# A change to a kernel

A Trainium2 kernel in raw Bass. Each change is traced through the code before it is run; then its result is given, and at the end why.

## The inputs

From the reference program:

~~~python
kernel_name = 'mk_macaron_d1_jaxref_r8_69a2a2'
_drawn_inputs = setup_inputs
def setup_inputs(seed: int=0):
    np.random.seed(seed)
    _w = jnp.asarray
    def _L0_attn_setup():
        import jax, jax.numpy as jnp
        import numpy as np
        COSINE_SIM_SCALE = 8.0
        LN_EPS = 1e-05
        HEADS = 8
        def _l2norm(t, eps=1e-12):
            return t * jax.lax.rsqrt(jnp.sum(t * t, axis=-1, keepdims=True) + eps)
        key = jax.random.key(seed)
        k1, k2, k3 = jax.random.split(key, 3)
        b, n, dim = (2, 256, 128)
        inner = 64
        return {'x': jax.random.normal(k1, (b, n, dim), dtype=jnp.float32), 'ln_w': jnp.ones((dim,), dtype=jnp.float32), 'ln_b': jnp.zeros((dim,), dtype=jnp.float32), 'w_qkv': jax.random.normal(k2, (dim, 3 * inner), dtype=jnp.float32) * 0.02, 'w_out': jax.random.normal(k3, (inner, dim), dtype=jnp.float32) * 0.02}
    _L0_attn_in = _L0_attn_setup()
    def _L0_ffn_setup():
        import jax, jax.numpy as jnp
        import numpy as np
        TEMPERATURE = 0.5
        CAPACITY_FACTOR = 1.25
        TOP_K = 1
        key = jax.random.key(seed)
        ks = jax.random.split(key, 5)
        B, S, D, H, E = (4, 256, 128, 256, 8)
        s = 0.02
        return {'x': jax.random.normal(ks[0], (B, S, D), jnp.float32), 'gate_w': jax.random.normal(ks[1], (E, D), jnp.float32) * s, 'gate_b': jnp.zeros((E,), jnp.float32), 'rms_w': jnp.ones((E,), jnp.float32), 'w1': jax.random.normal(ks[2], (E, D, H), jnp.float32) * s, 'b1': jnp.zeros((E, H), jnp.float32), 'w2': jax.random.normal(ks[3], (E, H, D), jnp.float32) * s, 'b2': jnp.zeros((E, D), jnp.float32)}
    _L0_ffn_in = _L0_ffn_setup()
    _d = {'L0_attn_x': _L0_attn_in['x'], 'L0_attn_ln_w': _L0_attn_in['ln_w'], 'L0_attn_ln_b': _L0_attn_in['ln_b'], 'L0_attn_w_qkv': _L0_attn_in['w_qkv'], 'L0_attn_w_out': _L0_attn_in['w_out'], 'L0_ffn_gate_w': _L0_ffn_in['gate_w'], 'L0_ffn_gate_b': _L0_ffn_in['gate_b'], 'L0_ffn_rms_w': _L0_ffn_in['rms_w'], 'L0_ffn_w1': _L0_ffn_in['w1'], 'L0_ffn_b1': _L0_ffn_in['b1'], 'L0_ffn_w2': _L0_ffn_in['w2'], 'L0_ffn_b2': _L0_ffn_in['b2']}
    _x0 = _d['L0_attn_x']
    _d['L0_attn_x'] = jax.random.normal(jax.random.fold_in(jax.random.key(seed), 1), (2, 1024, 128), dtype=_x0.dtype)
    del _x0
    return _d
def setup_inputs(seed=0):
    import zlib
    import numpy as np
    out = dict(_drawn_inputs(seed))
    spreads = {'L0_attn_ln_w': (1.0, 0.6),
     'L0_attn_ln_b': (0.0, 0.8),
     'L0_ffn_gate_b': (0.0, 0.8),
     'L0_ffn_rms_w': (1.0, 0.6),
     'L0_ffn_b1': (0.0, 0.1),
     'L0_ffn_b2': (0.0, 0.1)}
    factors = {'L0_attn_w_qkv': 4.813, 'L0_attn_w_out': 4.617, 'L0_ffn_gate_w': 8.0}
    for name, (base, spread) in spreads.items():
        noise = np.random.default_rng([zlib.crc32(name.encode()), seed]).standard_normal(out[name].shape)
        drawn = base * np.exp(spread * noise) if base else spread * noise
        out[name] = jnp.asarray(drawn.astype(out[name].dtype))
    for name, factor in factors.items():
        out[name] = (out[name] * factor).astype(out[name].dtype)
    return out
~~~

## The kernel

This version passes the check below. Parts that the changes do not touch are left out, as marked.

~~~python
from contextlib import ExitStack
import concourse.bass as bass
import numpy as np
from concourse import mybir
from concourse.alu_op_type import AluOpType as ALU
P = 128
BATCH, SEQ, DIM = 2, 1024, 128
TOKENS = BATCH * SEQ
TILES = TOKENS // P
GROUP_TILES = 4
GROUP = GROUP_TILES * P
GROUPS = TOKENS // GROUP
# ... lines 13 to 15 left out
PART = CHUNKS * P // WEIGHT_PARTS
WARM_UP = 12
LAG = 3
RING = 4
VECTOR_ROUNDS = ((1, 2, 5, 7, 11, 13, 15), (1, 3, 6, 7, 12, 13, 15))
HEADS, HEAD_DIM = 8, 8
INNER = HEADS * HEAD_DIM
QUADS = 2
ROW = 32
SPREAD = ROW // QUADS
BLOCKS = GROUP // ROW
SCALE = 8.0
# ... lines 28 to 36 stand in the diff
AT = dict(ln_stats=(0, 1), ln_aggregate=3, ln_normalise=(5, 7), ln_transpose=9, ln_copy=9, residual=(0, 1),
          gate_product=3, gate_logits=4, gate_shift=9, gate_tanh=11, gate_weight=12, att_stats=(3, 4),
          att_aggregate=6, att_normalise=(9, 11), att_transpose=14, att_copy=13, att_qkv=15, qk_squares=0,
          qk_copy=1, qk_sums=0, qk_guesses=1, qk_high=10, qk_transpose=12, q_copy=12, k_copy=12)
AT_ZERO = dict(AT, ln_stats=(2, 3), ln_aggregate=4, gate_logits=5)
AT_THIRD = dict(AT, ln_normalise=(6, 7), att_normalise=(10, 11), gate_shift=11, gate_tanh=12, gate_weight=13)
AT_LAST = dict(AT, ln_aggregate=5, ln_copy=7, residual=(0, 0), gate_product=5, gate_shift=11, gate_tanh=12,
               gate_weight=13, att_stats=(3, 4), att_normalise=(8, 9), att_transpose=12, att_copy=12, att_qkv=13,
               qk_copy=1, qk_guesses=1, qk_high=8, qk_transpose=11, q_copy=11, first_scores=12)
AT_FIRST = dict(AT, gate_product=8, gate_logits=8, gate_shift=12, gate_tanh=13, gate_weight=14)
BANK_H, BANK_Y, BANK_LN, BANK_YT, BANK_GATE = 0, 4, 5, 5, 7
BANK_YT_LAST = 6
BANK_QT, BANK_KT = 6, 7
FIRST_BANKS = BANK_LN, BANK_QT
# ... lines 51 to 53 left out
def score_items(q_group):
    full = [[(kt, 0, GROUP, 0)] for kt in range(GROUP_TILES * q_group)]
    d = GROUP_TILES * q_group
    diagonal = [[(d, 0, 512, 0)], [(d + 1, 128, 384, 0), (d + 3, 384, 128, 384)], [(d + 2, 256, 256, 0)]]
    return full + diagonal
def build(nc, x, ln_w, ln_b, w_qkv, w_out, gate_w, gate_b, rms_w, w1, b1, w2, b2, out):
# ... lines 60 to 66 left out
    with ctx:
        def sb(name, shape, dt=f32):
            return ctx.enter_context(nc.sbuf_tensor(name, shape, dt))
        def sem(name):
            return ctx.enter_context(nc.semaphore(name))
# ... lines 72 to 115 left out
        newton = sb("newton", [P, GROUP_TILES, 2 * HEADS])
        qk_raw = sb("qk_raw", [P, GROUP_TILES, 2 * INNER])
        qkn = sb("qkn", [P, 2, GROUP_TILES * HEADS, HEAD_DIM])
        q_stack = sb("q_stack", [P, GROUP_TILES * HEADS, ROW], f16)
        k_stack = sb("k_stack", [P, GROUP_TILES * HEADS, ROW], f16)
# ... lines 121 to 127 stand in the diff
        o_feat = sb("o_feat", [P, GROUP])
        ps = ctx.enter_context(nc.psum_tensor("ps", [P, 8, GROUP], f32))
        x_in = [sem(f"x_in{g}") for g in range(GROUPS)]
        small_in, b2_in, rows_in, wqkv_in, wout_in = (sem(n) for n in ("small_in", "b2_in", "rows_in", "wqkv_in", "wout_in"))
        w1_in = [sem(f"w1_in{k}") for k in range(WEIGHT_PARTS)]
# ... lines 133 to 140 left out
        bn_done, mv_done, var_done, rstd_done, xn_done, ln_t, xf_done = (
            [sem(f"{n}_{kind}") for kind in ("ffn", "att")]
            for n in ("bn_done", "mv_done", "var_done", "rstd_done", "xn_done", "ln_t", "xf_done"))
# ... lines 144 to 149 left out
        y_evac, y_t, resid = sem("y_evac"), sem("y_t"), sem("resid")
        qkv_mm, qkv_copied, sq_done, seed_done, newton_done, qkn_done, hi16_done, stack_done, stack_t, qT_done, kT_done = (
            sem(n) for n in ("qkv_mm", "qkv_copied", "sq_done", "seed_done", "newton_done", "qkn_done", "hi16_done",
                             "stack_done", "stack_t", "qT_done", "kT_done"))
        scores_done, exp_done, mask_done, pv_done = (sem(n) for n in ("scores_done", "exp_done", "mask_done", "pv_done"))
        v_zero = sem("v_zero")
        o_copied, rden_done, o_scaled_done, o_ready = sem("o_copied"), sem("rden_done"), sem("o_scaled_done"), sem("o_ready")
# ... lines 157 to 181 stand in the diff
                (q1 + 12, "q_stack", LAST), (q2 + 1, "k_stack", LAST),
                (q2 + 4, "project", (1, 0)), (q2 + 5, "project", (1, 1)),
                (q3 + 1, "project", (2, 0)), (q3 + 2, "project", (2, 1)), (q3 + 5, "ffn_ln", 0),
# ... lines 185 to 201 stand in the diff
            return v_ones[:, tiles, 4 * quad:4 * quad + 4, v_part(quad)]
        def vector_rounds(layer, c):
            return c in VECTOR_ROUNDS[layer]
        def rounded_until(layer, F, c):
            first, second = (len(chunks) for chunks in VECTOR_ROUNDS)
            here = sum(i <= c for i in VECTOR_ROUNDS[layer])
            return first * F + here if layer == 0 else second * F + (first - second) * GROUPS + here
        def ffn_groups(eng, layer, group):
            group(0)
            if layer == 0:
                for g in range(1, GROUPS - 1):
                    group(g)
            else:
                with eng.Fori(1, GROUPS - 1) as g:
                    group(g)
            group(GROUPS - 1)
# ... lines 218 to 221 left out
        def v_columns(qkv, quad):
            at = 2 * INNER + INNER // QUADS * quad
            return qkv[:, :, at:at + INNER // QUADS].rearrange("p t (h d) -> p t h d", h=4)
        def zero_fill(eng, tiles, done):
            eng.memset(v_ones[:, tiles, 0:4, HEAD_DIM + 1:ROW], 0.0).then_inc(done, 1)
            eng.memset(v_ones[:, tiles, 4:8, 0:SPREAD], 0.0).then_inc(done, 1)
            eng.memset(v_ones[:, tiles, 4:8, SPREAD + HEAD_DIM + 1:ROW], 0.0).then_inc(done, 1)
# ... lines 229 to 253 left out
        def low_features(eng, g):
            part = ds(g * GROUP, GROUP)
            eng.tensor_tensor(xT_lo[:, part], xf[:, FFN, :], xT_hi[:, part].bitcast(f32), ALU.subtract).then_inc(xT_ready, 1)
        def unit_vectors(eng, p):
            if p < LAST:
                eng.wait_ge(qkv_copied, p + 1)
            else:
                eng.wait_ge(job_emptied, job_number["qkv", 1] + 1)
# ... lines 262 to 282 left out
        def _(sp):
# ... lines 284 to 315 left out
            for g in range(GROUPS):
                for tiles in (halves if g == LAST else (range(GROUP_TILES),)):
                    t0, t1 = 4 * g + tiles[0], 4 * g + tiles[-1] + 1
                    sp.wait_ge(resid, GROUP_TILES * GROUPS + t1)
                    sp.dma_start(out_d[:, t0:t1, :], x_sb[:, t0:t1, :]).then_inc(out_stored, 16)
            sp.wait_ge(out_stored, 16 * (GROUPS + 1))
        @block.tensor
        def _(pe):
            def ln_transpose(kind, n, others):
# ... lines 325 to 327 left out
                pe.wait_ge(xf_done[kind], n)
                pe.wait_ge(xf_done[1 - kind], others)
                for i in range(GROUP_TILES):
                    if at_start:
                        pe.wait_ge(xn_done[kind], i + 1)
                    bank = FIRST_BANKS[i // 2] if at_start else BANK_LN
# ... lines 334 to 337 left out
            def gate_product(F):
                pe.wait_ge(xf_done[FFN], F + 1)
# ... lines 340 to 344 left out
            def up(layer, F, c, g):
# ... lines 346 to 348 left out
                bank = ps[:, BANK_H + c % RING, :]
# ... lines 350 to 365 left out
                pe.matmul(bank, w1_hi[:, w], xT_lo[:, cols_g], start=False, stop=True).then_inc(up_done, 1)
# ... lines 367 to 382 left out
            def y_transposes(F, bank=BANK_YT, ln_groups=GROUPS, att_groups=LAST):
                pe.wait_ge(y_evac, F + 1)
                if bank == BANK_LN:
                    pe.wait_ge(xf_done[FFN], ln_groups)
                    if att_groups:
                        pe.wait_ge(xf_done[ATT], att_groups)
                else:
                    pe.wait_ge(qkv_copied, LAST)
                for i in range(GROUP_TILES):
                    m = pe.transpose(ps[:, bank, P * i:P * i + P], yT[:, P * i:P * i + P], ident[:, :])
                m.then_inc(y_t, 1)
            def ffn_group(layer, g):
                F = GROUPS * layer + g
                last = isinstance(g, int) and g == LAST
                first = isinstance(g, int) and g == 0
                operands = layer == 0
                at = schedule(layer, g)
                for c in range(CHUNKS):
# ... lines 401 to 406 left out
                    if c == 0:
                        if layer or not first:
                            pe.wait_ge(y_evac, F)
                        down(layer, F, 0)
                        if not first:
                            y_transposes(F - 1, ln_groups=F + 1, att_groups=g - 1 if operands else LAST)
                    if layer == 1 and first and c == 3:
                        fill(len(jobs) - 1)
                    if c == at["gate_product"]:
                        if operands and g >= 3:
                            pe.wait_ge(kT_done, g - 2)
                        if operands and g >= 2:
                            pe.wait_ge(qkv_copied, g - 1)
                        if layer == 1 and first:
                            pe.wait_ge(job_emptied, len(jobs))
                        gate_product(F)
                    if operands and last and c == at["first_scores"]:
                        pe.wait_ge(qT_done, 1)
                        pe.wait_ge(kT_done, 1)
                        pe.wait_ge(gelu_done, CHUNKS * GROUPS - 2)
                        scores(0)
                    if c == at["ln_transpose"] and not last:
                        if layer or not first:
                            pe.wait_ge(resid, GROUP_TILES * F)
                        ln_transpose(FFN, F + 1, max(g - 1, 0) if layer == 0 else LAST)
                    if operands and g >= 2 and c == at["qk_transpose"]:
                        stack_transposes(g - 2)
                    if operands and g >= 1 and c == at["att_transpose"]:
                        pe.wait_ge(resid, GROUP_TILES * F)
# ... lines 436 to 442 stand in the diff
            def qkv_products(p):
                if p == 0:
                    pe.wait_ge(wqkv_in, 16)
                pe.wait_ge(xf_done[ATT], p + 1)
                if p == LAST - 1:
                    pe.wait_ge(qT_done, p)
                else:
                    pe.wait_ge(gate_logits_done, p + 2)
                    pe.wait_ge(qT_done, p)
                    pe.wait_ge(kT_done, p)
                for i in range(GROUP_TILES):
                    m = pe.matmul(ps[:, qkv_banks(p)[i // 2], 192 * (i % 2):192 * (i % 2) + 192], xf[:, ATT, P * i:P * i + P],
                                  wqkv_sb[:, :], start=True, stop=True)
                m.then_inc(qkv_mm, 1)
            def transpose_stack(stack, bank):
                dst = ps[:, bank, :].bitcast(f16)
                for quad in range(QUADS):
                    for i in range(GROUP_TILES):
                        src = stack[:, HEADS * i + 4 * quad:HEADS * i + 4 * quad + 4, :].rearrange("p h r -> p (h r)")
                        m = pe.transpose(dst[:, GROUP * quad + P * i:GROUP * quad + P * i + P], src, ident16[:, :])
                return m
            def stack_transposes(p):
                pe.wait_ge(stack_done, 2 * p + 2)
                pe.wait_ge(qkv_copied, p + 1)
                pe.wait_ge(gate_logits_done, p + 3)
                pe.wait_ge(qT_done, p)
# ... lines 469 to 509 stand in the diff
                bank = ps[:, job_bank(n), :]
                if n:
                    pe.wait_ge(job_emptied, n)
                if n == 0 or pair_of_job(n) != pair_of_job(n - 1):
                    pe.wait_ge(o_copied, pair_of_job(n))
                tiles = [slice(P * i, P * i + P) for i in range(GROUP_TILES)]
                if kind in ("q_stack", "k_stack"):
                    pe.wait_ge(stack_done, 2 * arg + 2)
                    m = transpose_stack(q_stack if kind == "q_stack" else k_stack, job_bank(n))
                elif kind in ("ln", "ffn_ln"):
                    norm = ATT if kind == "ln" else FFN
                    pe.wait_ge(xn_done[norm], GROUP_TILES * (LAST + 1 if kind == "ln" else GROUPS + 1))
                    for i, tile in enumerate(tiles):
                        m = pe.transpose(bank[:, tile], xn[:, norm, i, :], ident[:, :])
                elif kind == "qkv":
                    for i in halves[arg]:
                        m = pe.matmul(bank[:, 192 * (i % 2):192 * (i % 2) + 192], xf[:, ATT, tiles[i]], wqkv_sb[:, :],
                                      start=True, stop=True)
                elif kind == "project":
                    pair, half = arg
                    pe.wait_ge(o_ready, pair + 1)
                    for tile in tiles if half is None else [tiles[i] for i in halves[half]]:
                        m = pe.matmul(bank[:, tile], o_feat[:, tile], wout_sb[:, :], start=True, stop=True)
                m.then_inc(job_filled, 1)
            def keep_busy(times):
                for _ in range(times):
                    pe.matmul(ps[:, BANK_H + RING - 1, 0:P], ones[:, :], ones[:, :], start=True, stop=True)
# ... lines 537 to 540 left out
            pe.transpose(ps[:, BANK_GATE, 0:SMALL], small[:, :], ident[0:SMALL, 0:SMALL])
            pe.wait_ge(b2_in, 16)
            pe.matmul(ps[:, BANK_GATE, COL_B2:COL_B2 + 1], b2_sb[:, :], ones[0:EXPERTS, 0:1],
                      start=True, stop=True).then_inc(small_t, 1)
            keep_busy(2)
            ln_transpose(FFN, 0, 0)
            keep_busy(2)
            for c in range(LAG):
                up(0, 0, c, 0)
# ... lines 550 to 584 stand in the diff
                if half == 0:
                    pe.wait_ge(xf_done[FFN], 2 * GROUPS)
                for i in halves[half]:
                    m = pe.transpose(ps[:, bank, P * i:P * i + P], yT[:, P * i:P * i + P], ident[:, :])
                m.then_inc(y_t, 1)
        @block.scalar
        def _(act):
            def ffn_features(layer, F, g):
                act.wait_ge(ln_t[FFN], F + 1 - layer)
                act.wait_ge(xT_ready, F)
                act.wait_ge(gate_mm, F)
                nc.scalar.activation(xf[:, FFN, :], ps[:, BANK_LN, :], ACT.Copy).then_inc(xf_done[FFN], 1)
                act.wait_ge(xf_done[FFN], F + 1)
                nc.scalar.activation(xT_hi[:, ds(g * GROUP, GROUP)], xf[:, FFN, :], ACT.Copy).then_inc(hi_done, 1)
            def affine_features(p):
                act.wait_ge(ln_t[ATT], p + 1)
                act.wait_ge(qkv_mm, p)
                nc.scalar.activation(xf[:, ATT, :], ps[:, BANK_LN, :], ACT.Identity, bias=cols[:, COL_LNB:COL_LNB + 1],
                                     scale=cols[:, COL_LNW:COL_LNW + 1]).then_inc(xf_done[ATT], 1)
            def qkv_halves(p):
                return [(half, ps[:, qkv_banks(p)[half], 0:384].rearrange("p (t c) -> p t c", t=2)) for half in range(2)]
# ... lines 606 to 610 left out
            def copy_qkv(p):
# ... lines 612 to 617 left out
                for half, qkv in qkv_halves(p):
                    for quad in range(QUADS):
                        last = nc.scalar.activation(v_of(slice(4 * p + 2 * half, 4 * p + 2 * half + 2), quad),
                                                    v_columns(qkv, quad), ACT.Copy)
                last.then_inc(qkv_copied, 1)
            def copy_k(p):
                act.wait_ge(stack_t, p + 1)
                nc.scalar.activation(kT[:, :, GROUP * p:GROUP * p + GROUP],
                                     ps[:, BANK_KT, :].bitcast(f16).rearrange("p (a q) -> p a q", a=QUADS),
                                     ACT.Copy).then_inc(kT_done, 1)
# ... lines 628 to 636 left out
            def gelu(layer, F, c):
                n = CHUNKS * F + c
                act.wait_ge(up_done, n + 1)
                slot = c % RING
                bias = cols[:, COL_B1 + c:COL_B1 + c + 1]
                if not (isinstance(n, int) and n < RING):
                    act.wait_ge(split_done, n - RING + 1)
                    act.wait_ge(down_done, n - RING + 1)
                first = nc.scalar.activation(h[:, slot, :], ps[:, BANK_H + slot, :], ACT.Gelu, bias=bias)
                if not vector_rounds(layer, c):
# ... lines 647 to 659 stand in the diff
                if not (isinstance(F, int) and F == 0):
                    act.wait_ge(y_t, F)
                at_end = isinstance(F, int) and F == 2 * GROUPS - 1
                width = GROUP // 2 if at_end else GROUP
                for q0 in range(0, GROUP, width):
                    nc.scalar.activation(yT[:, q0:q0 + width], ps[:, BANK_Y, q0:q0 + width], ACT.Identity,
                                         bias=cols[:, COL_B2:COL_B2 + 1]).then_inc(y_evac, 1)
            def ffn_group(layer, g):
                F = GROUPS * layer + g
                last = isinstance(g, int) and g == GROUPS - 1
                first = isinstance(g, int) and g == 0
                operands = layer == 0
                at = schedule(layer, g)
                for c in range(CHUNKS):
                    if layer == 0 and first and c in (2, 5):
                        weight_hi(2 + c // 5)
                    if operands and last and c == CHUNKS - LAG + 1:
                        nc.scalar.activation(table_use[:, 1:2], ones[:, 0:1], ACT.Exp)
                    if operands and c == CHUNKS - 1 and last:
                        exp_scores(0)
                        exp_scores(1)
# ... lines 681 to 697 left out
                    if c == at["ln_copy"] and not last:
# ... lines 699 to 701 left out
            def weight_hi(k):
                part = slice(PART * k, PART * k + PART)
                act.wait_ge(w2_in[k], 16)
                nc.scalar.activation(w2_hi[:, part], w2_raw[:, part], ACT.Copy).then_inc(w2_hi_ready, 1)
# ... lines 706 to 709 left out
            nc.scalar.activation(xT_hi[:, 0:GROUP // 2], ps[:, BANK_LN, 0:GROUP // 2], ACT.Copy).then_inc(first_half_hi, 1)
            act.wait_ge(ln_t[FFN], 1)
            nc.scalar.activation(xT_hi[:, GROUP // 2:GROUP], ps[:, FIRST_BANKS[1], GROUP // 2:GROUP], ACT.Copy).then_inc(hi_done, 1)
# ... lines 713 to 715 left out
            for half in range(2):
                part = slice(GROUP // 2 * half, GROUP // 2 * half + GROUP // 2)
                copied = nc.scalar.activation(xf[:, FFN, part], ps[:, FIRST_BANKS[half], part], ACT.Copy)
            copied.then_inc(xf_done[FFN], 1)
            gelu(0, 0, 1)
# ... lines 721 to 728 stand in the diff
        @block.vector
        def _(dve):
            def x_tile(g, i):
                return x_sb[:, ds(4 * g + i, 1), :].rearrange("p a d -> p (a d)")
            def stats(kind, g, tiles):
# ... lines 734 to 781 left out
            def split(layer, F, c):
                n = CHUNKS * F + c
                slot = c % RING
# ... lines 785 to 787 left out
                if vector_rounds(layer, c):
                    dve.tensor_copy(h_hi[:, slot, :], h[:, slot, :]).then_inc(h_hi_done, 1)
# ... lines 790 to 817 left out
            def copy_k(p):
                dve.wait_ge(stack_t, p + 1)
                dve.tensor_copy(kT[:, :, GROUP * p:GROUP * p + GROUP],
                                ps[:, BANK_KT, :].bitcast(f16).rearrange("p (a q) -> p a q", a=QUADS)).then_inc(kT_done, 1)
            def copy_qkv(p):
# ... lines 823 to 827 left out
                for half, qkv in enumerate(halves_qkv):
                    for quad in range(QUADS):
                        last = dve.tensor_copy(v_of(slice(4 * p + 2 * half, 4 * p + 2 * half + 2), quad), v_columns(qkv, quad))
                last.then_inc(qkv_copied, 1)
            def own_squares(p):
                if p == LAST:
                    dve.wait_ge(job_emptied, job_number["qkv", 1] + 1)
                else:
                    dve.wait_ge(qkv_copied, p + 1)
                dve.tensor_tensor(sq[:, :, :], qk_raw[:, :, :], qk_raw[:, :, :], ALU.mult).then_inc(sq_done, 2)
            def stacks(p):
                dve.wait_ge(qkn_done, 2 * p + 2)
                if p == LAST:
                    dve.wait_ge(job_filled, job_number["k_stack", p - 1] + 1)
# ... lines 842 to 846 left out
            def copy_q(p):
                dve.wait_ge(stack_t, p + 1)
                dve.tensor_copy(qT[:, :, GROUP * p:GROUP * p + GROUP],
                                ps[:, BANK_QT, :].bitcast(f16).rearrange("p (a q) -> p a q", a=QUADS)).then_inc(qT_done, 1)
            def ffn_group(layer, g):
                F = GROUPS * layer + g
                last = isinstance(g, int) and g == LAST
                first = isinstance(g, int) and g == 0
                operands = layer == 0
                at = schedule(layer, g)
                for c in range(CHUNKS):
                    if c == at["ln_aggregate"] and not last:
                        wait_stats(FFN, F + 1)
# ... lines 860 to 903 left out
                    if layer == 1 and first:
# ... lines 905 to 908 left out
                        if c == 4:
                            dve.wait_ge(job_emptied, len(jobs))
# ... lines 911 to 918 left out
            def first_stats(F):
                stats(FFN, 0, range(GROUP_TILES))
                wait_stats(FFN, F)
                aggregate(FFN)
            def first_halves():
                for half, landed in enumerate((x_in_first, x_in[0])):
                    dve.wait_ge(landed, 16)
                    stats(FFN, 0, halves[half])
                    dve.wait_ge(bn_done[FFN], 2 * half + 2)
                    aggregate(FFN, halves[half])
            def weight_parts(k):
                part = slice(PART * k, PART * k + PART)
                dve.wait_ge(w1_in[k], 16)
                dve.tensor_copy(w1_hi[:, part], w1_raw[:, part]).then_inc(w1_hi_ready, 1)
                dve.wait_ge(w1_hi_ready, k + 1)
# ... lines 934 to 940 stand in the diff
                dve.reciprocal(rden[:, :, :], split_rows[:, :, :, HEAD_DIM]).then_inc(rden_done, 1)
                dve.wait_ge(rden_done, pair + 1)
                if pair == 0:
                    dve.wait_ge(o_zero, 1)
                dve.tensor_tensor(o_scaled[:, :, :].rearrange("p b (q s) -> p b q s", q=QUADS)[:, :, :, 0:HEAD_DIM],
                                  split_rows[:, :, :, 0:HEAD_DIM],
                                  rden[:, :, :].unsqueeze(3).to_broadcast([P, BLOCKS, QUADS, HEAD_DIM]),
                                  ALU.mult).then_inc(o_scaled_done, 1)
                dve.wait_ge(o_scaled_done, pair + 1)
                if pair:
                    dve.wait_ge(job_filled, job_number["project", (pair - 1, 1)] + 1)
                dve.transpose(o_feat[:, :], o_scaled[:, :, :].rearrange("p b r -> p (b r)")).then_inc(o_ready, 1)
            def empty(n):
                _, kind, arg = jobs[n]
                bank = ps[:, job_bank(n), :]
                dve.wait_ge(job_filled, n + 1)
                if kind == "q_stack":
                    dve.tensor_copy(qT[:, :, GROUP * arg:GROUP * arg + GROUP],
                                    bank.bitcast(f16).rearrange("p (a q) -> p a q", a=QUADS)).then_inc(job_emptied, 1)
                elif kind == "k_stack":
                    dve.tensor_copy(kT[:, :, GROUP * arg:GROUP * arg + GROUP], bank.bitcast(f16).rearrange("p (a q) -> p a q", a=QUADS)).then_inc(job_emptied, 1)
                elif kind == "ln":
                    dve.wait_ge(qkv_mm, LAST)
                    dve.tensor_scalar(xf[:, ATT, :], bank, cols[:, COL_LNW:COL_LNW + 1], cols[:, COL_LNB:COL_LNB + 1],
                                      ALU.mult, ALU.add).then_inc(job_emptied, 1)
                elif kind == "qkv":
# ... lines 967 to 970 left out
                    for quad in range(QUADS):
                        last = dve.tensor_copy(v_of(slice(t0, t0 + 2), quad), v_columns(qkv, quad))
                    last.then_inc(job_emptied, 1)
                elif kind == "ffn_ln":
                    dve.wait_ge(gate_mm, GROUPS)
                    dve.tensor_copy(xf[:, FFN, :], bank).then_inc(xf_done[FFN], 1)
                    dve.wait_ge(xf_done[FFN], GROUPS + 1)
                    dve.tensor_copy(xT_hi[:, 0:GROUP], bank).then_inc(job_emptied, 1)
                elif kind == "project":
                    pair, half = arg
                    b, qg, _ = units[QUADS * pair]
                    t0 = SEQ // P * b + GROUP_TILES * qg
                    first, end = (0, GROUP_TILES) if half is None else (halves[half][0], halves[half][1] + 1)
                    xi = x_sb[:, t0 + first:t0 + end, :].rearrange("p t d -> p (t d)")
                    dve.tensor_tensor(xi, bank[:, P * first:P * end], xi, ALU.add).then_inc(job_emptied, 1)
# ... lines 986 to 991 left out
            dve.tensor_copy(cols[:, :], ps[:, BANK_GATE, 0:SMALL + 1]).then_inc(cols_ready, 1)
            for half, rounded in enumerate((first_half_hi, hi_done)):
                part = slice(GROUP // 2 * half, GROUP // 2 * half + GROUP // 2)
# ... lines 995 to 1002 left out
            dve.wait_ge(resid, GROUP_TILES * GROUPS)
# ... lines 1004 to 1008 left out
            for n, (at, kind, arg) in enumerate(jobs[:-1]):
# ... lines 1010 to 1016 left out
                if (kind, arg) == ("project", (0, 1)):
                    stacks(LAST - 1)
                    dve.wait_ge(job_emptied, n + 1)
# ... lines 1020 to 1029 left out
                if kind == "ffn_ln":
                    dve.wait_ge(job_emptied, n + 1)
                    low_features(dve, 0)
            dve.wait_ge(job_emptied, len(jobs) - 1)
# ... lines 1034 to 1039 left out
        def _(pool):
# ... lines 1041 to 1045 left out
            def ln_once(n):
                pool.wait_ge(mv_done[FFN], GROUP_TILES * n + GROUP_TILES)
                add_eps(FFN, mean_var[:, FFN, :, 1])
                pool.wait_ge(var_done[FFN], n + 1)
                pool.wait_ge(xn_done[FFN], GROUP_TILES * n)
                power(rstd[:, FFN, :], var_eps[:, FFN, :]).then_inc(rstd_done[FFN], 1)
# ... lines 1052 to 1061 left out
            def ffn_group(layer, g):
                F = GROUPS * layer + g
                last = isinstance(g, int) and g == LAST
# ... lines 1065 to 1084 left out
            pool.affine_select(ident[:, :], ones[:, :], [[1, P]], ALU.is_equal, 0.0, base=0,
                               channel_multiplier=-1).then_inc(const_ready, 1)
            pool.memset(stack_words(q_stack), 0.0).then_inc(const_self, 1)
            pool.memset(stack_words(k_stack), 0.0).then_inc(const_self, 1)
            pool.memset(wout_sb[:, :], 0.0).then_inc(const_self, 1)
            for quad in range(QUADS):
                one = SPREAD * quad + HEAD_DIM
                pool.memset(v_ones[:, :, 4 * quad:4 * quad + 4, one:one + 1], 1.0).then_inc(const_self, 1)
            zero_fill(pool, slice(TILES // 2, TILES), const_self)
            ln_once(0)
            for k in range(4):
                part = slice(PART * k, PART * k + PART)
                pool.wait_ge(w2_hi_ready, k + 1)
                if k == 0:
                    pool.wait_ge(xn_done[FFN], GROUP_TILES)
                pool.tensor_tensor(w2_lo[:, part], w2_raw[:, part], w2_hi[:, part].bitcast(f32),
                                   ALU.subtract).then_inc(w2_ready, 1)
            ffn_group(0, 0)
            pool.wait_ge(const_ready, 1)
# ... lines 1104 to 1120 stand in the diff
           "L0_ffn_rms_w", "L0_ffn_w1", "L0_ffn_b1", "L0_ffn_w2", "L0_ffn_b2"]
def kernel(**inputs):
    import concourse.bacc as bacc
    from concourse.bass_utils import run_bass_kernel_spmd
    nc = bacc.Bacc("TRN2", target_bir_lowering=False, num_devices=1)
    arrays, args = {}, []
    for name in _INPUTS:
        a = np.ascontiguousarray(inputs[name])
        arrays[f"in_{name}"] = a
        args.append(nc.dram_tensor(f"in_{name}", a.shape, mybir.dt.from_np(a.dtype), kind="ExternalInput").ap())
    out = nc.dram_tensor("out_x", (BATCH, SEQ, DIM), mybir.dt.float32, kind="ExternalOutput").ap()
    build(nc, *args, out)
    return run_bass_kernel_spmd(nc, [arrays], core_ids=[0]).results[0]["out_x"]
~~~

## The check

Each version is built for the chip and then run in the instruction-level simulator with its race detector on. The run must end, and the outputs must be finite and agree with the reference within bounds. A version can fail by a data race, a semaphore race, a deadlock, NaN or inf, wrong values, a read of memory that it has not written, or a refusal by the build. The simulator fills memory that was never written with NaN and refuses most reads of bytes that still belong to an earlier tile.

## Change 1, to the kernel above

~~~diff
--- before.py
+++ after.py
@@ -28,9 +28,10 @@
 LN_EPS = 1e-5
 L2_EPS = 1e-12
 RMS_EPS = float(np.finfo(np.float32).eps)
-S_SETS = 3
-P_SLOTS = 8
-PV_LAG = 3
+SET = 3
+P_SETS = 5
+EARLY_SETS = 3
+PV_LAG, PV_LAG_MASKED = 3, 4
 FFN, ATT = 0, 1
 Q_GROUPS = SEQ // GROUP
 LAST = GROUPS - 1
@@ -121,7 +122,7 @@
         qT = sb("qT", [P, QUADS, TOKENS], f16)
         kT = sb("kT", [P, QUADS, TOKENS], f16)
         v_ones = sb("v_ones", [P, TILES, HEADS, ROW])
-        probs = sb("probs", [P, P_SLOTS, 2, GROUP])
+        probs = sb("probs", [P, P_SETS, SET, GROUP])
         o_blocks = sb("o_blocks", [P, BLOCKS, ROW])
         o_scaled = sb("o_scaled", [P, BLOCKS, ROW])
         rden = sb("rden", [P, BLOCKS, QUADS])
@@ -157,25 +158,65 @@
         o_zero = sem("o_zero")
         job_filled, job_emptied = sem("job_filled"), sem("job_emptied")
         units = [(b, qg, quad) for b in range(BATCH) for qg in range(Q_GROUPS) for quad in range(QUADS)]
-        steps = []
-        for u, (b, qg, quad) in enumerate(units):
+        pairs = len(units) // QUADS
+        slots, steps = [], []
+        for pair in range(pairs):
+            b, qg, _ = units[QUADS * pair]
             items = score_items(qg)
             for k, item in enumerate(items):
-                for pair in range(2):
-                    steps.append(dict(unit=u, b=b, qg=qg, quad=quad, pair=pair, item=item, first=(k == 0),
-                                      last=(k == len(items) - 1), local=k,
-                                      diagonal=any(kt >= GROUP_TILES * qg for kt, *_ in item)))
+                width = sum(w for _, _, w, _ in item)
+                together = width < GROUP
+                diagonal = any(kt >= GROUP_TILES * qg for kt, *_ in item)
+                first_slot = len(slots)
+                for quads in ([range(QUADS)] if together else [[quad] for quad in range(QUADS)]):
+                    for j in range(4):
+                        slots.append(dict(pair=pair, b=b, qg=qg, item=item, diagonal=diagonal, j=j, opens=(k == 0),
+                                          heads=[(quad, width * n) for n, quad in enumerate(quads)]))
+                for quad in range(QUADS):
+                    steps.append(dict(pair=pair, b=b, quad=quad, item=item, diagonal=diagonal,
+                                      slot=first_slot if together else first_slot + 4 * quad,
+                                      base=width * quad if together else 0,
+                                      opens=(k == 0 and quad == 0),
+                                      closes=(k == len(items) - 1 and quad == QUADS - 1)))
+        quad_steps = len(steps)
+        sizes = [2] * EARLY_SETS
+        sizes += [SET] * ((len(slots) - sum(sizes)) // SET - 1) + [2, 1]
+        assert sum(sizes) == len(slots)
+        first_slot = [sum(sizes[:n]) for n in range(len(sizes))]
+        set_of_slot = [n for n, size in enumerate(sizes) for _ in range(size)]
+        slots_of = [range(first_slot[n], first_slot[n] + sizes[n]) for n in range(len(sizes))]
+        def set_bank(n):
+            return 2 * (n % 2) if n < EARLY_SETS else SET * (n % 2)
+        def banks_free_after(n):
+            mine = range(set_bank(n), set_bank(n) + sizes[n])
+            users = [m for m in range(n) if any(bank in mine for bank in range(set_bank(m), set_bank(m) + sizes[m]))]
+            return max(users) + 1 if users else 0
+        def steps_reading(n):
+            return [k for k, st in enumerate(steps) if any(set_of_slot[st["slot"] + j] == n for j in range(4))]
+        def mask_regions(n):
+            regions = []
+            for i, slot in enumerate(slots_of[n]):
+                if not slots[slot]["diagonal"]:
+                    continue
+                starts = sorted(at + base for _, base in slots[slot]["heads"] for *_, at in slots[slot]["item"])
+                if regions and regions[-1][2] == starts and regions[-1][1] == i:
+                    regions[-1][1] = i + 1
+                else:
+                    regions.append([i, i + 1, starts])
+            return regions
         masks_until, n_masks = [], 0
-        for st in steps:
-            n_masks += len(st["item"]) if st["diagonal"] else 0
+        for n in range(len(sizes)):
+            n_masks += sum(len(starts) for _, _, starts in mask_regions(n))
             masks_until.append(n_masks)
-        quad_steps = len(steps) // 2
-        quads_until_unit = [max(i for i, st in enumerate(steps) if st["unit"] == u) // 2 + 1 for u in range(len(units))]
-        last_quad = [n - 1 for n in quads_until_unit]
+        last_set = [set_of_slot[st["slot"] + 3] for st in steps]
+        turn_of_step = [last_set[k] + (PV_LAG_MASKED if st["diagonal"] else PV_LAG) for k, st in enumerate(steps)]
+        turn_of_step = [max(turn_of_step[:k + 1]) for k in range(quad_steps)]
+        steps_until_pair = [sum(st["pair"] <= pair for st in steps) for pair in range(pairs)]
+        last_mask_of_pair = [max(n for n in range(len(sizes)) if any(slots[i]["pair"] == pair and slots[i]["diagonal"] for i in slots_of[n]))
+                             for pair in range(pairs)]
         halves = ((0, 1), (2, 3))
         SEED_OPS = 4
-        pairs = len(units) // QUADS
-        first_of_pair = [0] + [quads_until_unit[QUADS * i - 1] for i in range(1, pairs)]
+        first_of_pair = [0] + steps_until_pair[:-1]
         q1, q2, q3 = first_of_pair[1:]
         jobs = [(q1, "ln", LAST), (q1 + 1, "project", (0, 0)), (q1 + 2, "project", (0, 1)),
                 (q1 + 5, "qkv", 0), (q1 + 6, "qkv", 1), (q1 + 7, "q_stack", LAST - 1), (q1 + 8, "k_stack", LAST - 1),
@@ -185,17 +226,13 @@
                 (quad_steps, "project", (pairs - 1, None))]
         assert len({at for at, *_ in jobs}) == len(jobs)
         job_number = {(kind, arg): n for n, (_, kind, arg) in enumerate(jobs)}
-        def score_set(s):
-            return s % 2 if s < 4 else (s - 2) % S_SETS
-        def set_reader(s):
-            return s - 2 if s in (2, 3) else None if s == 4 or s < 2 else s - S_SETS
         def output_bank(pair):
             return 7 - pair % 2
         def job_bank(n):
             at = jobs[n][0]
-            return 13 - output_bank(steps[2 * min(at, quad_steps - 1)]["unit"] // QUADS)
+            return 13 - output_bank(steps[min(at, quad_steps - 1)]["pair"])
         def pair_of_job(n):
-            return steps[2 * min(jobs[n][0], quad_steps - 1)]["unit"] // QUADS
+            return steps[min(jobs[n][0], quad_steps - 1)]["pair"]
         def v_part(quad):
             return slice(SPREAD * quad, SPREAD * quad + HEAD_DIM)
         def v_of(tiles, quad):
@@ -436,7 +473,7 @@
                         ln_transpose(ATT, g - 1, min(g + 2, GROUPS))
                     if operands and g >= 1 and c == at["att_qkv"]:
                         qkv_products(g - 1)
-                    if operands and last and c >= at["att_qkv"]:
+                    if operands and last and 0 <= c - at["att_qkv"] < EARLY_SETS - 1:
                         if c == at["att_qkv"]:
                             pe.wait_ge(gelu_done, CHUNKS * GROUPS)
                         scores(1 + c - at["att_qkv"])
@@ -469,41 +506,46 @@
                 pe.wait_ge(kT_done, p)
                 transpose_stack(q_stack, BANK_QT)
                 transpose_stack(k_stack, BANK_KT).then_inc(stack_t, 1)
-            def scores(s):
-                st = steps[s]
-                if set_reader(s) is not None:
-                    pe.wait_ge(exp_done, set_reader(s) + 1)
-                for kt, q0, width, at in st["item"]:
-                    k0 = SEQ * st["b"] + P * kt
-                    qc = SEQ * st["b"] + GROUP * st["qg"] + q0
-                    for hd in range(2):
-                        j = 2 * st["pair"] + hd
-                        rows = slice(ROW * j, ROW * j + ROW)
-                        m = pe.matmul(ps[:, 2 * score_set(s) + hd, at:at + width], kT[rows, st["quad"], k0:k0 + P],
-                                      qT[rows, st["quad"], qc:qc + width], start=True, stop=True)
+            def scores(n):
+                if banks_free_after(n):
+                    pe.wait_ge(exp_done, banks_free_after(n))
+                parts = max(len(slots[i]["item"]) * len(slots[i]["heads"]) for i in slots_of[n])
+                for part in range(parts):
+                    for i in slots_of[n]:
+                        slot = slots[i]
+                        pieces = [(quad, base, piece) for quad, base in slot["heads"] for piece in slot["item"]]
+                        if part >= len(pieces):
+                            continue
+                        quad, base, (kt, q0, width, at) = pieces[part]
+                        k0 = SEQ * slot["b"] + P * kt
+                        qc = SEQ * slot["b"] + GROUP * slot["qg"] + q0
+                        rows = slice(ROW * slot["j"], ROW * slot["j"] + ROW)
+                        bank = set_bank(n) + i - first_slot[n]
+                        m = pe.matmul(ps[:, bank, base + at:base + at + width], kT[rows, quad, k0:k0 + P],
+                                      qT[rows, quad, qc:qc + width], start=True, stop=True)
                 m.then_inc(scores_done, 1)
             def pv(k):
-                s = 2 * k
-                st = steps[s]
-                pair = st["unit"] // QUADS
+                st = steps[k]
+                pair = st["pair"]
                 bank = output_bank(pair)
-                opens, closes = st["first"] and st["quad"] == 0, st["last"] and st["quad"] == QUADS - 1
-                if opens and pair == 0:
+                if st["opens"] and pair == 0:
                     pe.wait_ge(kT_done, LAST - 1)
-                if opens and pair == 1:
+                if st["opens"] and pair == 1:
                     pe.wait_ge(resid, GROUP_TILES * GROUPS)
-                if opens and pair > 1:
+                if st["opens"] and pair > 1:
                     pe.wait_ge(job_emptied, sum(at < k for at, *_ in jobs))
                 if st["diagonal"]:
-                    pe.wait_ge(mask_done, masks_until[s + 1])
+                    pe.wait_ge(mask_done, masks_until[last_set[k]])
                 else:
-                    pe.wait_ge(exp_done, s + 2)
+                    pe.wait_ge(exp_done, last_set[k] + 1)
                 for n, (kt, q0, width, at) in enumerate(st["item"]):
                     for j in range(4):
+                        slot = st["slot"] + j
+                        held = probs[:, set_of_slot[slot] % P_SETS, slot - first_slot[set_of_slot[slot]], :]
                         m = pe.matmul(ps[ROW * j:ROW * j + ROW, bank, q0:q0 + width],
                                       v_ones[:, SEQ // P * st["b"] + kt, 4 * st["quad"] + j, :],
-                                      probs[:, (s + j // 2) % P_SLOTS, j % 2, at:at + width],
-                                      start=(opens and n == 0), stop=(closes and n == len(st["item"]) - 1))
+                                      held[:, st["base"] + at:st["base"] + at + width],
+                                      start=(st["opens"] and n == 0), stop=(st["closes"] and n == len(st["item"]) - 1))
                 m.then_inc(pv_done, 1)
             def fill(n):
                 _, kind, arg = jobs[n]
@@ -550,35 +592,32 @@
             ffn_groups(nc.tensor, 0, lambda g: ffn_group(0, g))
             pe.wait_ge(qT_done, 2)
             pe.wait_ge(wout_in, 16 * HEADS)
-            next_job = 0
-            for k in range(quad_steps + PV_LAG):
-                if k < quad_steps:
-                    st = steps[2 * k]
-                    if st["first"]:
-                        p = Q_GROUPS * st["b"] + st["qg"]
-                        if p < GROUPS // 2:
-                            pe.wait_ge(kT_done, p + 1)
-                        else:
-                            pe.wait_ge(job_emptied, job_number["k_stack", p] + 1)
-                    for s in (2 * k, 2 * k + 1):
-                        if s < 4:
-                            continue
-                        if s == 4:
-                            pe.wait_ge(qkv_copied, LAST)
-                            pe.wait_ge(y_evac, GROUPS)
-                            pe.wait_ge(xf_done[FFN], GROUPS)
-                        scores(s)
-                    if k == 0:
-                        y_transposes(LAST, BANK_YT_LAST)
-                if k >= PV_LAG:
-                    if k == quad_steps + PV_LAG - 1:
+            y_transposes(LAST, BANK_YT_LAST)
+            next_job, next_step = 0, 0
+            for n in range(EARLY_SETS, max(turn_of_step) + 1):
+                if n == EARLY_SETS:
+                    pe.wait_ge(qkv_copied, LAST)
+                    pe.wait_ge(y_evac, GROUPS)
+                    pe.wait_ge(xf_done[FFN], GROUPS)
+                if n < len(sizes):
+                    for i in slots_of[n]:
+                        if slots[i]["opens"] and slots[i]["j"] == 0:
+                            p = Q_GROUPS * slots[i]["b"] + slots[i]["qg"]
+                            if p < GROUPS // 2:
+                                pe.wait_ge(kT_done, p + 1)
+                            else:
+                                pe.wait_ge(job_emptied, job_number["k_stack", p] + 1)
+                    scores(n)
+                while next_step < quad_steps and turn_of_step[next_step] == n:
+                    if next_step == quad_steps - QUADS:
+                        pe.wait_ge(exp_done, len(sizes) - 1)
                         for c in range(LAG):
-                            pe.wait_ge(exp_done, len(steps) - 2 + c // 2 + 1)
                             up(1, GROUPS, c, 0)
-                    pv(k - PV_LAG)
-                    if jobs[next_job][0] == k - PV_LAG:
+                    pv(next_step)
+                    if jobs[next_job][0] == next_step:
                         fill(next_job)
                         next_job += 1
+                    next_step += 1
             ffn_groups(nc.tensor, 1, lambda g: ffn_group(1, g))
             for half, bank in enumerate((BANK_YT, BANK_YT_LAST)):
                 pe.wait_ge(y_evac, 2 * GROUPS + half)
@@ -647,13 +686,12 @@
                     nc.scalar.activation(h_hi[:, slot, :], ps[:, BANK_H + slot, :], ACT.Gelu, bias=bias).then_inc(gelu_done, 1)
                 else:
                     first.then_inc(gelu_done, 1)
-            def exp_scores(s):
-                act.wait_ge(scores_done, s + 1)
-                if s >= P_SLOTS:
-                    act.wait_ge(pv_done, (s - P_SLOTS) // 2 + 1)
-                width = sum(w for _, _, w, _ in steps[s]["item"])
-                bank = 2 * score_set(s)
-                nc.scalar.activation(probs[:, s % P_SLOTS, :, 0:width], ps[:, bank:bank + 2, 0:width], ACT.Exp,
+            def exp_scores(n):
+                act.wait_ge(scores_done, n + 1)
+                if n >= P_SETS:
+                    act.wait_ge(pv_done, max(steps_reading(n - P_SETS)) + 1)
+                bank = set_bank(n)
+                nc.scalar.activation(probs[:, n % P_SETS, 0:sizes[n], :], ps[:, bank:bank + sizes[n], :], ACT.Exp,
                                      scale=SCALE).then_inc(exp_done, 1)
             def evacuate_y(F):
                 act.wait_ge(down_done, CHUNKS * F + CHUNKS)
@@ -721,8 +759,8 @@
             gelu(0, 0, 2)
             weight_hi(1)
             ffn_groups(nc.scalar, 0, lambda g: ffn_group(0, g))
-            for s in range(2, len(steps)):
-                exp_scores(s)
+            for n in range(2, len(sizes)):
+                exp_scores(n)
             for c in range(LAG):
                 gelu(1, GROUPS, c)
             ffn_groups(nc.scalar, 1, lambda g: ffn_group(1, g))
@@ -934,7 +972,7 @@
                 dve.tensor_tensor(w1_lo[:, part], w1_raw[:, part], w1_hi[:, part].bitcast(f32),
                                   ALU.subtract).then_inc(w1_ready, 1)
             def output(pair):
-                dve.wait_ge(pv_done, quads_until_unit[QUADS * pair + QUADS - 1])
+                dve.wait_ge(pv_done, steps_until_pair[pair])
                 dve.transpose(o_blocks[:, :, :].rearrange("p b r -> p (b r)"), ps[:, output_bank(pair), :]).then_inc(o_copied, 1)
                 dve.wait_ge(o_copied, pair + 1)
                 split_rows = o_blocks[:, :, :].rearrange("p b (q s) -> p b q s", q=QUADS)
@@ -1104,17 +1142,18 @@
             pool.tensor_copy(ident16[:, :], ident[:, :]).then_inc(const_ready, 1)
             for g in range(1, GROUPS):
                 ffn_group(0, g)
-            for s, st in enumerate(steps):
-                if not st["diagonal"]:
+            for n in range(len(sizes)):
+                if not mask_regions(n):
                     continue
-                pool.wait_ge(exp_done, s + 1)
-                for _, _, _, at in st["item"]:
-                    region = probs[:, s % P_SLOTS, :, at:at + P]
-                    pool.affine_select(region, region, [[0, 2], [1, P]], ALU.is_ge, 0.0, base=0,
-                                       channel_multiplier=-1).then_inc(mask_done, 1)
-                if s == 5:
+                pool.wait_ge(exp_done, n + 1)
+                for i0, i1, starts in mask_regions(n):
+                    for at in starts:
+                        region = probs[:, n % P_SETS, i0:i1, at:at + P]
+                        pool.affine_select(region, region, [[0, i1 - i0], [1, P]], ALU.is_ge, 0.0, base=0,
+                                           channel_multiplier=-1).then_inc(mask_done, 1)
+                if n == EARLY_SETS:
                     ln_twice(LAST)
-                if s == 2 * last_quad[3] + 1:
+                if n == last_mask_of_pair[1]:
                     ln_once(GROUPS)
             ffn_groups(nc.gpsimd, 1, lambda g: ffn_group(1, g))
 _INPUTS = ["L0_attn_x", "L0_attn_ln_w", "L0_attn_ln_b", "L0_attn_w_qkv", "L0_attn_w_out", "L0_ffn_gate_w", "L0_ffn_gate_b",
~~~

### Trace

1. Hunks in order.
- Constants: `S_SETS`, `P_SLOTS` and the one `PV_LAG` become `SET = 3`, `P_SETS = 5`, `EARLY_SETS = 3` and lags 3 and 4 (masked).
- `probs` goes from 8x2 to 5x3 rows of 512 fp32, so 16 rows become 15.
- The tables `slots`, `steps`, `sizes`, `set_bank`, `turn_of_step` and `steps_until_pair` replace the old ones, and `first_of_pair` is rebuilt.
- `score_set` and `set_reader` go; `job_bank` and `pair_of_job` index steps directly.
- The early scores in the last layer-0 group that start at `att_qkv` are limited to sets 1 and 2.
- `scores`, `pv` and the PE main loop are rewritten around sets and turns.
- `exp_scores`, its loop, the wait in `output` and the Pool mask loop now count in sets.

2. Sizes by hand. `TOKENS = 2048`, `GROUP = 512`, `GROUPS = 4`, `Q_GROUPS = 2`, `LAST = 3`. `score_items(0)` gives 3 items of widths 512, 384+128 = 512, and 256; `score_items(1)` gives 4 full items plus those 3. A 512-wide item makes 8 slots (two quads, four j) and the 256-wide one makes 4 shared slots. Slots per pair are therefore 20, 52, 20, 52, which start at 0, 20, 72, 92 and total 144. `sizes` is 2,2,2, then 45 threes, then 2,1: 6+135+3 = 144, so the assert holds with 50 sets. For a middle set m >= 3 the slots are 6+3(m-3) to 8+3(m-3).

3. Steps: two per item, so 6, 14, 6, 14, and `quad_steps = 40`. `first_of_pair = [0, 6, 20, 26]`, so q1 = 6, q2 = 20, q3 = 26. Jobs fall at steps 6, 7, 8, 11, 12, 13, 14, 18, 21, 24, 25, 27, 28, 31 and 40. They ascend, as `fill(next_job)` needs.

4. Score banks. Sets 0, 1, 2 take banks 0-1, 2-3, 0-1; set 3 takes 3-5; set 4 takes 0-2; after that they alternate. `banks_free_after(2)` = 1, (3) = 2 because set 1 held bank 3, (4) = 3, and (5) = 4. Could set 3 overwrite bank 4 or 5 while Y or LN data is still in use? `pe.wait_ge(y_evac, GROUPS)`, `xf_done[FFN]` and `qkv_copied` precede it, and `qkv_products(2)` already waited on `xf_done[ATT]` at 3. No overlap is found here.

5. Row tiles in one bank. The Trainium skill's PSUM page warns that different row tiles must not write one bank at the same time. Inside a set each slot has its own bank and its own `rows`, and the `part` loop returns to a bank with the same row tile. Reuse across sets is held by `exp_done`. The warning is met.

6. Does exp read PSUM that was never written? `exp_scores` now reads all 512 columns. Item 1 fills 0-384 and 384-512, and the shared slot fills 0-256 and 256-512 by `base`. Every column of every slot is covered.

7. PV accumulation. `opens` is true only for item 0, quad 0, and that matmul covers columns 0-512 in each of the four 32-partition quadrants. Every later write of the pair adds to it with `start=False`. By the skill's PSUM page the bits are cleared per bank and quadrant, and all four quadrants are started. Interleaving the quads keeps the sum correct.

8. Masks. The Pool loop issues `len(starts)` operations per region, and `masks_until` sums the same lists. Set 3 has regions, so `ln_twice(LAST)` is reached; `last_mask_of_pair[1]` is picked among sets with a diagonal slot, so `ln_once(GROUPS)` is reached too. Diagonal steps wait on `masks_until[last_set[k]]`. The counts agree.

9. Is there a cycle through `P_SETS = 5`? `scores(n)` needs exp of about n-2, which needs the readers of set n-7. Four consecutive slots span at most two size-3 sets, so those readers have `last_set` at most n-6 and a turn of at most n-2. They are issued before turn n. The closing step spans sets 47 to 49 but no later set reuses their slots. This ring does not block.

10. Next come the operand waits in the main loop. At turn n the loop first tests `slots[i]["opens"] and slots[i]["j"] == 0`, waits, calls `scores(n)`, and only then runs `while ... turn_of_step[next_step] == n` with `pv` and `fill`. So a wait at turn n is met only by a `fill` from an earlier turn.

11. Pair 1 (p = 1): slot 20 lies in set 7 (slots 18-20), and the wait is `kT_done >= 2`. That comes from the layer-0 `stack_transposes(1)`, already queued. Satisfied.

12. Pair 2 (p = 2): slot 72 lies in set 25 (slots 72-74), and the wait is for job `("k_stack", 2)`, placed at step q1+8 = 14. Step 14 is pair 1, item 4, quad 0: slots 52-55. Slot 55 is in set 19, so its turn is 19+4 = 23. The fill precedes turn 25, with two turns to spare.

13. Pair 3 (p = 3): its first slot is 92, which `(92-6)//3 = 28` places in set 31 (slots 90-92). The slot has `opens` and j = 0, so before `scores(31)` PE runs `pe.wait_ge(job_emptied, job_number["k_stack", p] + 1)`. Counting the list: ln 0, projects 1 and 2, qkv 3 and 4, stacks 5 and 6 for group 2, q_stack 7, k_stack 8 for group 3. The value waited for is 9.

14. When is job 8 filled? It stands at `(q2 + 1, "k_stack", LAST)`, step 21. Step 21 is pair 2, item 0, quad 1: slots 76-79. `(79-6)//3 = 24`, so `last_set` = 27 (slots 78-80). Pair 2 has qg = 0, so all its items are diagonal and the lag is `PV_LAG_MASKED = 4`, giving turn 31. Step 20 has slots 72-75, last set 26, turn 30, so the running maximum leaves 31 unchanged.

15. The wait stands at the head of turn 31, while `pv(21)` and `fill(8)` stand later in the same turn on the same PE queue. Can anything else raise `job_emptied` to 9? Every printed increment is in `empty(n)`, which begins with `dve.wait_ge(job_filled, n + 1)`, and `job_filled` is raised only by PE's `fill`. By the end of turn 30 PE has filled jobs 0 to 7 only, since step 18 holds job 7 and step 21 has not run. The semaphore stops at 8, PE waits on itself, and the other engines then run dry. With lag 3, step 21 would have had turn 30, which shows the masked lag made the cycle.

16. The end of the loop: `up(1, GROUPS, c, 0)` uses banks 0-2 after `exp_done` 49, while set 49 sits in bank 3. This would be sound, but it is never reached.

17. Weighing: bank reuse, masks, accumulation and the `probs` ring showed no fault. The self-wait at turn 31 is certain on every schedule, because it rests on program order in one queue and on counts fixed by the tables. The DVE job loop is partly left out, yet it cannot empty a job that PE has not filled. The forecast is a hang with PE at `job_emptied >= 9`.

Verdict before the run: it deadlocks (chance of passing: 3 in 100).

### Result

The version deadlocked.

~~~text
DeadlockException: Deadlock detected!
simulate(): machine quiescent with 23 timeline(s) still parked — deadlock:
  core 0 I-1232: parked on SemWait { wait: SyncWait { sync_type: semaphore, id: 182, ant_name: Some("job_emptied"), wait_mode: sem_ge_imm, wait_value: Some(9), wait_reg: None }, receive_overhead_ns: 12 }
  core 0 I-2538: parked on SemWait { wait: SyncWait { sync_type: semaphore, id: 171, ant_name: Some("scores_done"), wait_mode: sem_ge_imm, wait_value: Some(32), wait_reg: None }, receive_overhead_ns: 4 }
  core 0 I-3634: parked on SemWait { wait: SyncWait { sync_type: semaphore, id: 181, ant_name: Some("job_filled"), wait_mode: sem_ge_imm, wait_value: Some(9), wait_reg: None }, receive_overhead_ns: 7 }
  core 0 I-4396: parked on SemWait { wait: SyncWait { sync_type: semaphore, id: 172, ant_name: Some("exp_done"), wait_mode: sem_ge_imm, wait_value: Some(32), wait_reg: None }, receive_overhead_ns: 35 }
[cut]
~~~

## Trying a fix

Steps 13 to 15 of the trace found this fault: PE I-1232 waits for `job_emptied` 9 before `scores(31)`, while job 8 is filled later in turn 31. The parked `scores_done` 32, `job_filled` 9 and `exp_done` 32 follow from it. The fill must precede turn 31; step `q2` has turn 30.

~~~diff
--- before.py
+++ after.py
@@ -221,5 +221,5 @@
         jobs = [(q1, "ln", LAST), (q1 + 1, "project", (0, 0)), (q1 + 2, "project", (0, 1)),
                 (q1 + 5, "qkv", 0), (q1 + 6, "qkv", 1), (q1 + 7, "q_stack", LAST - 1), (q1 + 8, "k_stack", LAST - 1),
-                (q1 + 12, "q_stack", LAST), (q2 + 1, "k_stack", LAST),
+                (q1 + 12, "q_stack", LAST), (q2, "k_stack", LAST),
                 (q2 + 4, "project", (1, 0)), (q2 + 5, "project", (1, 1)),
                 (q3 + 1, "project", (2, 0)), (q3 + 2, "project", (2, 1)), (q3 + 5, "ffn_ln", 0),
~~~

Job 8 now follows `pv(20)` in turn 30. Its pair, its bank 6, its number and the count `sum(at < k)` at each pair opening stay as they were. Its `o_copied` wait of 2 needs `pv_done` 20, and steps 0 to 19 are issued earlier. Job steps stay distinct and ascending. The left-out part of the DVE job loop might depend on `at`, and turns after 31 have not run yet; both risks look small. Chance of passing: 86 in 100.

The patched version passed the check.

The pass confirms that the wait for job 8 is now met, and that the left-out job loop takes it at `q2`; the patched version was not run on a chip. The patch cures the fault. It gives up one step of separation: `fill(8)` now waits on `o_copied` directly after `pv(20)`, before `pv(21)`. By the printed code, running the due steps ahead of the operand wait in each turn would also remove the cycle; that version was not run.

## Why change 1 failed

The deciding rule comes from the code: one queue runs in program order, so a wait cannot be met by work that stands behind it in that queue. In the passing kernel job 8 was filled at k = 24, where `k - PV_LAG` is 21, before pair 3 opened at k = 26. A chip would hang too (not run); the Trainium skill's page on debugging hangs names unsatisfiable semaphore waits as a cause.

The trace in hindsight. The forecast of the trace was right, and for the right cause. Steps 13 to 15 decided it.

One claim is too wide. Step 10 says a wait at turn n "is met only by a `fill` from an earlier turn"; pair 1 waits on `kT_done`, which the `copy_k` functions raise, as step 11 itself uses. Step 1 is wrong that the wait in `output` counts in sets: `steps_until_pair` counts steps, as `pv_done` does. The recounted slots, sets, turns and job numbers hold.

Step 15 leans on the DVE job loop, partly left out, and step 17 says so; the result settles that doubt. The sound verdicts of steps 4 to 9 are consistent with the pass of the patched version.

To carry over. When a change regroups a loop into turns that wait first and fill afterwards, compute, for each semaphore wait at the head of a turn that depends on a fill from the same queue, the turn of that fill; it must be strictly earlier, and a longer lag can push it into the waiting turn. For a wait further down in a turn, the work that meets it need only stand before the wait in the queue.
